# A change to a kernel

A Trainium2 kernel in Tile for eight cores. Each change is traced through the code before it is run; then its result is given, and at the end why.

## The inputs

From the reference program:

~~~python
kernel_name = 'mk_recurrent_d1_jaxref_r8_5b6736'
_drawn_inputs = setup_float32
def setup_float32(seed: int=0):
    np.random.seed(seed)
    _w = jnp.asarray
    def _L0_attn_setup():
        import jax, jax.numpy as jnp
        import numpy as np
        N_HEAD = 16
        PAGE_SIZE = 32
        ROPE_THETA = 10000.0
        def _rope_tables(T, D, dtype):
            inv = 1.0 / ROPE_THETA ** (np.arange(0, D, 2, dtype=np.float32) / D)
            ang = np.outer(np.arange(T, dtype=np.float32), inv)
            return (jnp.asarray(np.cos(ang), dtype), jnp.asarray(np.sin(ang), dtype))
        def _apply_rope(x, cos, sin):
            x1 = x[..., 0::2]
            x2 = x[..., 1::2]
            c = cos[None, :, None, :]
            s = sin[None, :, None, :]
            out = jnp.stack([x1 * c - x2 * s, x1 * s + x2 * c], axis=-1)
            return out.reshape(x.shape)
        key = jax.random.key(0)
        ks = jax.random.split(key, 6)
        B, T, E = (2, 256, 128)
        L = E // 2
        sc = lambda fan: 1.0 / np.sqrt(fan)
        return {'x': jax.random.normal(ks[0], (B, T, E), jnp.float32), 'wq': jax.random.normal(ks[1], (E, E), jnp.float32) * sc(E), 'w_down': jax.random.normal(ks[2], (E, L), jnp.float32) * sc(E), 'wk_up': jax.random.normal(ks[3], (L, E), jnp.float32) * sc(L), 'wv_up': jax.random.normal(ks[4], (L, E), jnp.float32) * sc(L), 'wo': jax.random.normal(ks[5], (E, E), jnp.float32) * sc(E)}
    _L0_attn_in = _L0_attn_setup()
    def _L0_ffn_setup():
        import jax, jax.numpy as jnp
        import numpy as np
        B, F, D, H, E, K = (4, 256, 128, 256, 8, 2)
        key = jax.random.key(0)
        ks = jax.random.split(key, 9)
        sc = lambda k, shape, fan_in: jax.random.normal(k, shape, jnp.float32) * fan_in ** (-0.5)
        return {'x': jax.random.normal(ks[0], (B, F, D), jnp.float32), 'rw1': sc(ks[1], (D, D), D), 'rb1': jnp.zeros((D,), jnp.float32), 'rw2': sc(ks[2], (D, E), D), 'rb2': jnp.zeros((E,), jnp.float32), 'ew1': sc(ks[3], (E, D, H), D), 'eb1': jnp.zeros((E, H), jnp.float32), 'ew2': sc(ks[4], (E, H, D), H), 'eb2': jnp.zeros((E, D), jnp.float32)}
    _L0_ffn_in = _L0_ffn_setup()
    _d = {'L0_attn_x': _L0_attn_in['x'], 'L0_attn_wq': _L0_attn_in['wq'], 'L0_attn_w_down': _L0_attn_in['w_down'], 'L0_attn_wk_up': _L0_attn_in['wk_up'], 'L0_attn_wv_up': _L0_attn_in['wv_up'], 'L0_attn_wo': _L0_attn_in['wo'], 'L0_ffn_rw1': _L0_ffn_in['rw1'], 'L0_ffn_rb1': _L0_ffn_in['rb1'], 'L0_ffn_rw2': _L0_ffn_in['rw2'], 'L0_ffn_rb2': _L0_ffn_in['rb2'], 'L0_ffn_ew1': _L0_ffn_in['ew1'], 'L0_ffn_eb1': _L0_ffn_in['eb1'], 'L0_ffn_ew2': _L0_ffn_in['ew2'], 'L0_ffn_eb2': _L0_ffn_in['eb2']}
    _x0 = _d['L0_attn_x']
    _d['L0_attn_x'] = jax.random.normal(jax.random.fold_in(jax.random.key(0), 1), (8, 512, 128), dtype=_x0.dtype)
    del _x0
    return _d
def setup_float32(seed=0):
    import zlib
    import numpy as np
    out = dict(_drawn_inputs(seed))
    spreads = {'L0_ffn_rb1': (0.0, 0.65),
     'L0_ffn_rb2': (0.0, 0.52),
     'L0_ffn_eb1': (0.0, 0.8),
     'L0_ffn_eb2': (0.0, 0.8)}
    factors = {}
    for name, (base, spread) in spreads.items():
        noise = np.random.default_rng([zlib.crc32(name.encode()), seed]).standard_normal(out[name].shape)
        drawn = base * np.exp(spread * noise) if base else spread * noise
        out[name] = jnp.asarray(drawn.astype(out[name].dtype))
    for name, factor in factors.items():
        out[name] = (out[name] * factor).astype(out[name].dtype)
    return out
def setup_inputs():
    return {k: jnp.asarray(v).astype(jnp.bfloat16) for k, v in setup_float32(0).items()}
~~~

## The kernel

This version passes the check below.

~~~python
from contextlib import ExitStack
import ml_dtypes
import numpy as np
from concourse import bass, masks, mybir
from concourse.replica_groups import get_dma_mask_from_physical, logical_to_physical_core_id
F32 = mybir.dt.float32
BF16 = mybir.dt.bfloat16
I32 = mybir.dt.int32
U32 = mybir.dt.uint32
ACT = mybir.ActivationFunctionType
ALU = mybir.AluOpType
AX = mybir.AxisListType
ENG = mybir.EngineType
T, E, H, D = 512, 128, 16, 8
L = 64
NE, HID = 8, 256
NT = T // 128
PAGE = 32
BIG = 1.0e30
EPS = 1e-5
SCALE = float(1.0 / np.sqrt(8.0))
SAFE = 75.0
FULL = [list(range(8))]
POOL_KZ = (8, 9, 10, 11, 12, 13, 14, 15)
def input_shard_spec():
    return {"L0_attn_x": (("core_a", "core_b", "hbm"), None, None)}
def _tables():
    bf = ml_dtypes.bfloat16
    inv = 1.0 / 10000.0 ** (np.arange(0, D, 2, dtype=np.float32) / D)
    ang = np.outer(np.arange(T, dtype=np.float32), inv)
    cos, sin = np.cos(ang), np.sin(ang)
    f = np.arange(128)
    pair = (f % D) // 2
    ropec = cos[:, pair].T
    ropes = sin[:, pair].T * np.where(f % 2 == 0, -1.0, 1.0)[:, None]
    rope = np.concatenate([ropec, ropes], axis=1)
    page = np.arange(T) // PAGE
    ext = np.zeros((128, 2, T), np.float32)
    hmask = np.zeros((128, H), np.float32)
    for half, base in ((0, 64), (1, 0)):
        ext[base:base + 8, 0] = 1.0
        for p in range(16):
            ext[base + 8 + p, 0] = page == p
            ext[base + 8 + p, 1] = np.where(page < p, -BIG, 0.0)
        for j in range(8):
            h = half * 8 + j
            hmask[h * 8:h * 8 + 8, h] = 1.0
            hmask[base + j, h] = 1.0
            hmask[base + 8:base + 24, h] = 1.0
    bo = np.zeros((128, H), np.float32)
    bo[f, f // D] = 1.0
    small = np.concatenate([hmask, bo, np.tile(np.arange(8, dtype=np.float32), (128, 1))], axis=1)
    return rope.astype(bf), ext.reshape(128, 2 * T).astype(bf), small.astype(np.float32)
def kernel(tc, ins, outs):
    nc = tc.nc
    out = outs[0]
    g = {k.replace("L0_attn_", "").replace("L0_ffn_", "f_"): v for k, v in ins.items()}
    rope_d, ext_d, small_d = [nc.inline_tensor(t, name=n) for t, n in zip(_tables(), ("c_rope", "c_ext", "c_small"))]
    V, S, P, G = nc.vector, nc.scalar, nc.gpsimd, nc.tensor
    with tc.sbuf_pool(name="cst", bufs=1) as cst, \
            tc.sbuf_pool(name="pp", bufs=4) as pp, \
            tc.sbuf_pool(name="wk", bufs=2) as wk, \
            tc.psum_pool(name="psA", bufs=1) as psA, \
            tc.psum_pool(name="psY", bufs=1) as psY, \
            tc.psum_pool(name="psV", bufs=2) as psV:
        def sb(shape, dt, name):
            return cst.tile(shape, dt, name=name)
        recv = [sb([64, 7, 2, 128], BF16, f"recv{i}") for i in range(NT)]
        with ExitStack() as late, tc.manual_schedule(engines={ENG.PE, ENG.Activation, ENG.DVE, ENG.Pool, ENG.SP}):
            x_sb = sb([128, NT, E], BF16, "x_sb")
            xs = g["x"][0].rearrange("(j p) e -> p j e", p=128)
            nc.sync.dma_start(out=x_sb[:, 0:2], in_=xs[:, 0:2])
            S.dma_start(out=x_sb[:, 2:4], in_=xs[:, 2:4])
            wd = sb([128, L], BF16, "wd")
            nc.sync.dma_start(out=wd[:], in_=g["w_down"][:, :])
            rw1 = sb([128, 128], BF16, "rw1")
            nc.sync.dma_start(out=rw1[:], in_=g["f_rw1"][:, :])
            ew1 = [sb([128, 2, HID], BF16, f"ew1_{i}") for i in range(4)]
            def ld_ew1(i, eng):
                eng.dma_start(out=ew1[i][:], in_=g["f_ew1"][2 * i:2 * i + 2].rearrange("e d h -> d e h"))
            ld_ew1(0, S)
            wkv = sb([64, 2, 128], BF16, "wkv")
            nc.sync.dma_start(out=wkv[:, 0], in_=g["wk_up"][:, :])
            rope = sb([128, 2, T], BF16, "rope")
            nc.sync.dma_start(out=rope[:], in_=rope_d[:, :].rearrange("p (c t) -> p c t", c=2))
            nc.sync.dma_start(out=wkv[:, 1], in_=g["wv_up"][:, :])
            wq = sb([128, 128], BF16, "wq")
            nc.sync.dma_start(out=wq[:], in_=g["wq"][:, :])
            for i in (1, 2, 3):
                ld_ew1(i, nc.sync)
            kq = sb([128, 4, T], BF16, "kq")
            kx = (kq[:, 0], kq[:, 2])
            qx = (kq[:, 1], kq[:, 3])
            fr = (slice(0, 64), slice(64, 128))
            extv = ext_d[:, :].rearrange("p (c t) -> p c t", c=2)
            nc.sync.dma_start(out=kq[64:128, 0:2], in_=extv[64:128])
            nc.sync.dma_start(out=kq[0:64, 2:4], in_=extv[0:64])
            ew2 = [sb([128, 4, 2, 128], BF16, f"ew2_{i}") for i in range(2)]
            for i in range(2):
                nc.sync.dma_start(out=ew2[i][:], in_=g["f_ew2"][4 * i:4 * i + 4].rearrange("e (c p) d -> p e c d", p=128))
            eb2 = sb([NE, 128], BF16, "eb2")
            nc.sync.dma_start(out=eb2[:], in_=g["f_eb2"][:, :])
            wo = sb([128, 128], BF16, "wo")
            nc.sync.dma_start(out=wo[:], in_=g["wo"][:, :])
            x_pm = sb([128, NT, E], BF16, "x_pm")
            for b in range(2):
                nc.sync.dma_start(out=x_pm[64 * b:64 * b + 64], in_=g["x"][0].rearrange("(j a b) e -> b a j e", a=64, b=2)[b])
            ident = sb([128, 128], BF16, "ident")
            masks.make_identity(nc, ident[:])
            bias_in = sb([17, 128], BF16, "bias_in")
            P.dma_start(out=bias_in[0:16], in_=g["f_eb1"][:, :].rearrange("e (c p) -> (e c) p", p=128))
            P.dma_start(out=bias_in[16:17], in_=g["f_rb1"][:].rearrange("(o p) -> o p", o=1))
            rw2 = sb([128, NE], BF16, "rw2")
            P.dma_start(out=rw2[:], in_=g["f_rw2"][:, :])
            rb2 = sb([128, NE], BF16, "rb2")
            P.dma_start(out=rb2[:], in_=g["f_rb2"][:].partition_broadcast(128))
            small = sb([128, 40], F32, "small")
            P.dma_start(out=small[:], in_=small_d[:, :])
            hmask = small[:, 0:16]
            bo = small[:, 16:32]
            iota8 = small[:, 32:40]
            wz = sb([128, T], BF16, "wz")
            epsb = sb([128, 1], F32, "epsb")
            scr = sb([128, 1], F32, "scr")
            V.memset(wz[:], 0.0)
            V.memset(epsb[:], EPS)
            for r in recv[0:2]:
                V.memset(r[:], 0.0)
            wt = psY.tile([128, T], F32, name="warm", tag="y")
            def filler(n=1, w=T):
                for _ in range(n):
                    G.matmul(wt[:, 0:w], wz[:, 0:128], wz[:, 0:w], start=True, stop=True)
            filler(5)
            xn = sb([128, NT, E], BF16, "xn")
            stats = sb([128, NT, 6], F32, "stats")
            mv = sb([128, NT, 2], F32, "mv")
            rstd = sb([128, NT], F32, "rstd")
            xnT = sb([128, T], BF16, "xnT")
            tps = [psV.tile([128, 2, 128], BF16, name="tp", tag="v") for _ in range(2)]
            def ln_stats(hf):
                for j in (2 * hf, 2 * hf + 1):
                    V.bn_stats(out=stats[:, j], in_=x_sb[:, j])
                for j in (2 * hf, 2 * hf + 1):
                    V.bn_aggr(out=mv[:, j], in_=stats[:, j])
                sl = slice(2 * hf, 2 * hf + 2)
                S.activation(rstd[:, sl], mv[:, sl, 1], ACT.Sqrt, bias=epsb[:])
            def ln_apply(hf):
                sl = slice(2 * hf, 2 * hf + 2)
                V.reciprocal(rstd[:, sl], rstd[:, sl])
                for j in (2 * hf, 2 * hf + 1):
                    V.tensor_scalar(xn[:, j], x_sb[:, j], mv[:, j, 0:1], rstd[:, j:j + 1], ALU.subtract, ALU.mult)
                for j in (2 * hf, 2 * hf + 1):
                    G.transpose(tps[hf][:, j - 2 * hf], xn[:, j], ident[:])
            with tc.psum_pool(name="psI", bufs=3) as psI:
                ln_stats(0)
                wdp = psI.tile([64, 128], BF16, name="wdp", tag="i")
                G.transpose(wdp[:], wd[:], ident[:])
                wdT = sb([64, 128], BF16, "wdT")
                S.copy(wdT[:], wdp[:])
                filler(2)
                ln_stats(1)
                wcp = psI.tile([128, 128], F32, name="wcp", tag="i")
                G.matmul(wcp[:], wdT[:], wkv[:, 0], start=True, stop=True)
                wkvc = sb([128, 2, 128], BF16, "wkvc")
                filler(1, 128)
                S.activation(scr[:], epsb[:], ACT.Silu)
                S.copy(wkvc[:, 0], wcp[:])
                ln_apply(0)
                filler(1, 256)
                ln_apply(1)
                filler(1, 256)
                btp = psI.tile([128, 17], BF16, name="btp", tag="i")
                G.transpose(btp[:], bias_in[:], ident[0:17, 0:17])
                for hf in range(2):
                    V.tensor_copy(xnT[:, 256 * hf:256 * hf + 256], tps[hf][:].rearrange("p a b -> p (a b)"))
                bT = sb([128, 17], F32, "bT")
                V.tensor_copy(bT[:], btp[:])
            wqs = sb([128, 64, 2], BF16, "wqs")
            wks = sb([128, 64, 2], BF16, "wks")
            def swap(dst, src):
                sv = src.rearrange("p (i two) -> p i two", two=2)
                P.tensor_copy(dst[:, :, 0], sv[:, :, 1])
                P.tensor_copy(dst[:, :, 1], sv[:, :, 0])
            rh = sb([128, T], BF16, "rh")
            hT = [sb([128, 2, T], BF16, f"hT{e}") for e in range(NE)]
            Pz = sb([128, 2, 8, 128], BF16, "Pz")
            xnTd = sb([128, 8, 2, 64], BF16, "xnTd")
            vrep = sb([128, 8, 8, 2, D + 1], BF16, "vrep")
            kz = sb([128, 8, 8, 2, 64], BF16, "kz")
            amax = sb([128, 2], F32, "amax")
            gate = sb([128, NT, NE], F32, "gate")
            gt2 = sb([128, NT, NE], F32, "gt2")
            gbf = sb([128, NT, NE], BF16, "gbf")
            gT = sb([NE, T], BF16, "gT")
            gB = sb([128, NE, T], BF16, "gB")
            gd = nc.dram_tensor("gates_rows", [NE, T], BF16)
            rt = {}
            def rot_mm(w, wt_, which):
                p = psV.tile([128, T], F32, name="p", tag="v")
                G.matmul(p[:], wt_, xnT[:], start=True, stop=True)
                t = wk.tile([128, T], BF16, name=f"t{which}")
                rt[w, which] = (p, t)
            def rot_mul(w, which):
                p, t = rt[w, which]
                V.tensor_mul(t[:], p[:], rope[:, which])
            def rot_max(w):
                V.tensor_reduce(amax[:, w:w + 1], rt[w, 0][0][:], AX.X, ALU.max, apply_absolute_value=True)
            def rot_add(w):
                (_, t1), (_, t2) = rt[w, 0], rt[w, 1]
                V.tensor_add(kq[fr[0], w], t1[fr[0]], t2[fr[0]])
            def rot_add_pool(w):
                (_, t1), (_, t2) = rt[w, 0], rt[w, 1]
                P.tensor_add(kq[fr[1], 2 + w], t1[fr[1]], t2[fr[1]])
            def kzmul(h):
                eng = P if h in POOL_KZ else V
                eng.tensor_scalar(kz[:, h // 2, :, h % 2], kx[h // 8].rearrange("p (c k) -> p c k", k=64), hmask[:, h:h + 1], None, ALU.mult)
            with tc.psum_pool(name="psF", bufs=4) as psF:
                rps = psV.tile([128, T], F32, name="rps", tag="v")
                G.matmul(rps[:], rw1[:], xnT[:], start=True, stop=True)
                def ffn1(e):
                    ps = [psF.tile([128, T], F32, name="ffps", tag="f") for _ in range(2)]
                    for c in range(2):
                        G.matmul(ps[c][:], ew1[e // 2][:, e % 2, 128 * c:128 * c + 128], xnT[:], start=True, stop=True)
                    for c in range(2):
                        S.activation(hT[e][:, c], ps[c][:], ACT.Silu, bias=bT[:, 2 * e + c:2 * e + c + 1])
                S.activation(rh[:], rps[:], ACT.Silu, bias=bT[:, 16:17])
                P.memset(vrep[:], 0.0)
                P.memset(vrep[0:64, :, :, 0, D:D + 1], 1.0)
                P.memset(vrep[64:128, :, :, 1, D:D + 1], 1.0)
                swap(wks, wkvc[:, 0])
                swap(wqs, wq[:])
                P.memset(Pz[:, :, :, 0:64], 0.0)
                for hh in range(2):
                    P.tensor_copy(xnTd[:, :, hh], xnT[:].rearrange("p (c k) -> p c k", k=64))
                rot_mm(0, wkvc[:, 0], 0)
                ffn1(0)
                rot_mm(0, wks[:].rearrange("p a b -> p (a b)"), 1)
                rot_mul(0, 0)
                lgp = psA.tile([128, NT, NE], F32, name="lgp", tag="a")
                for j in range(NT):
                    G.matmul(lgp[:, j], rh[:, 128 * j:128 * j + 128], rw2[:], start=True, stop=True)
                lg = sb([128, NT, NE], F32, "lg")
                V.tensor_tensor(lg[:], lgp[:], rb2[:].unsqueeze(1).to_broadcast([128, NT, NE]), ALU.add)
                ffn1(1)
                mx = sb([128, NT, 8], F32, "mx")
                mi = sb([128, NT, 8], U32, "mi")
                dd = sb([128, NT], F32, "dd")
                mif = sb([128, NT, 2], F32, "mif")
                w01 = sb([128, NT, 2], F32, "w01")
                for j in range(NT):
                    V.max(mx[:, j], lg[:, j])
                V.tensor_sub(dd[:], mx[:, :, 0], mx[:, :, 1])
                for j in range(NT):
                    V.max_index(mi[:, j], mx[:, j], lg[:, j])
                V.tensor_copy(mif[:], mi[:, :, 0:2])
                S.activation(dd[:], dd[:], ACT.Tanh, scale=0.5)
                P.tensor_scalar(w01[:, :, 0], dd[:], 0.5, 0.5, ALU.mult, ALU.add)
                P.tensor_scalar(w01[:, :, 1], dd[:], -0.5, 0.5, ALU.mult, ALU.add)
                rot_mul(0, 1)
                for k, dst in ((0, gate), (1, gt2)):
                    V.tensor_tensor(dst[:], iota8.unsqueeze(1).to_broadcast([128, NT, NE]), mif[:, :, k:k + 1].to_broadcast([128, NT, NE]), ALU.is_equal)
                for k, dst in ((0, gate), (1, gt2)):
                    P.tensor_mul(dst[:], dst[:], w01[:, :, k:k + 1].to_broadcast([128, NT, NE]))
                P.tensor_add(gbf[:], gate[:], gt2[:])
                rot_add_pool(0)
                for r in recv[2:4]:
                    P.memset(r[:], 0.0)
                rot_max(0)
                rot_add(0)
                wcp2 = psA.tile([128, 128], F32, name="wcp2", tag="a")
                G.matmul(wcp2[:], wdT[:], wkv[:, 1], start=True, stop=True)
                V.tensor_copy(wkvc[:, 1], wcp2[:])
                ffn1(2)
                filler()
                ffn1(3)
                rot_mm(1, wqs[:].rearrange("p a b -> p (a b)"), 1)
                ffn1(4)
                rot_mm(1, wq[:], 0)
                gtp = psA.tile([NE, NT, 128], BF16, name="gtp", tag="a")
                for j in range(NT):
                    G.transpose(gtp[:, j], gbf[:, j], ident[:])
                V.tensor_copy(gT[:], gtp[:].rearrange("e j t -> e (j t)"))
                yps = psY.tile([128, T], F32, name="yps", tag="y")
                G.matmul(yps[:], ident[:], xnT[:], start=True, stop=False)
                nc.sync.dma_start(out=gd[:, :], in_=gT[:])
                for e2 in range(4):
                    nc.sync.dma_start(out=gB[:, 2 * e2:2 * e2 + 2], in_=gd[2 * e2:2 * e2 + 2, :].partition_broadcast(128))
                rot_mul(1, 1)
                rot_mul(1, 0)
                rot_add_pool(1)
                rot_max(1)
                sq = sb([128, 2], F32, "sq")
                V.tensor_mul(sq[:], amax[:], amax[:])
                rot_add(1)
                G.matmul(yps[:], eb2[:], gT[:], start=False, stop=False)
                vr = [psV.tile([128, 4, 128], F32, name="vr", tag="v") for _ in range(2)]
                def vrep_mm(c4):
                    for c in range(4):
                        G.matmul(vr[c4][:, c], xnTd[:, 4 * c4 + c].rearrange("p a b -> p (a b)"), wkvc[:, 1], start=True, stop=True)
                def vrep_out(c4):
                    for hh in range(2):
                        rows = slice(64 * hh, 64 * hh + 64)
                        V.tensor_copy(vrep[rows, 4 * c4:4 * c4 + 4, :, hh, 0:D], vr[c4][rows].rearrange("p c (g two d) -> p c g two d", two=2, d=D)[:, :, :, hh])
                ffn1(5)
                ffn1(6)
                bps = psA.tile([1, 2, H], F32, name="bps", tag="a")
                for w in range(2):
                    G.matmul(bps[:, w], sq[:, w:w + 1], bo, start=True, stop=True)
                vrep_mm(0)
                vrep_mm(1)
                bsb = sb([1, 2, H], F32, "bsb")
                bpr = sb([1, H], F32, "bpr")
                bmx = sb([1, 1], F32, "bmx")
                flag = sb([1, 1], I32, "flag")
                kzmul(0)
                V.tensor_copy(bsb[:], bps[:])
                kzmul(1)
                V.tensor_mul(bpr[:], bsb[:, 0], bsb[:, 1])
                kzmul(2)
                V.tensor_reduce(bmx[:], bpr[:], AX.X, ALU.max)
                kzmul(3)
                V.tensor_scalar(flag[:], bmx[:], float((SAFE / SCALE) ** 2), None, ALU.is_le)
                for h in POOL_KZ:
                    kzmul(h)
                ffn1(7)
                for _ in range(2):
                    G.matmul(yps[:], wz[:, 0:128], wz[:], start=False, stop=False)
            def gating(e):
                V.tensor_mul(hT[e][:], hT[e][:], gB[:, e].unsqueeze(1).to_broadcast([128, 2, T]))
            def ffn2(e, cs=(0, 1)):
                for c in cs:
                    G.matmul(yps[:], ew2[e // 4][:, e % 4, c], hT[e][:, c], start=False, stop=(e == NE - 1 and c == 1))
            cc = late.enter_context(tc.collective(replica_groups=FULL, shared_outs=[r[:] for r in recv], sems=NT))
            with tc.psum_pool(name="psS", bufs=2) as psS:
                safe = nc.values_load(flag[:], min_val=0, max_val=1)
                with tc.If(safe < 1):
                    mt = sb([128, NT, 128], BF16, "mt")
                    V.memset(mt[:], 0.0)
                    for h2 in range(8):
                        half, base = h2 // 4, 64 * (1 - h2 // 4)
                        km = [wk.tile([128, T], BF16, name=f"km{u}") for u in range(2)]
                        for u in range(2):
                            V.tensor_scalar(km[u][:], kx[half], hmask[:, 2 * h2 + u:2 * h2 + u + 1], None, ALU.mult)
                        for j in range(NT):
                            ps = psS.tile([128, 2, T], F32, name="mxps", tag="s")
                            for u in range(2):
                                G.matmul(ps[:, u], qx[half][:, 128 * j:128 * j + 128], km[u][:], start=True, stop=True)
                            c0 = base + (2 * h2) % 8
                            V.tensor_reduce(mt[:, j, c0:c0 + 2], ps[:], AX.X, ALU.max, negate=True)
                    mtp = psA.tile([128, NT, 128], BF16, name="mtp", tag="a")
                    for j in range(NT):
                        G.transpose(mtp[:, j], mt[:, j], ident[:])
                    for i, base in ((0, 64), (1, 0)):
                        V.tensor_copy(qx[i][base:base + 8], mtp[base:base + 8].rearrange("p a b -> p (a b)"))
                wo2 = sb([128, 128], BF16, "wo2")
                P.tensor_scalar(wo2[:], wo[:], 0.5, None, ALU.mult)
                units = []
                blocks = [(qb, gi, c) for gi in range(8) for qb in (3, 2) for c in range(2 * qb + 1)]
                units += [("b", blocks[c0:c0 + 8]) for c0 in range(0, len(blocks), 8)]
                units += [("h", [(qb, gi, 2 * qb + 1) for qb in (3, 2) for gi in range(8)])]
                for qb in (1, 0):
                    blocks = [(qb, gi, c) for c in range(2 * qb + 1) for gi in range(8)]
                    units += [("b", blocks[c0:c0 + 8]) for c0 in range(0, len(blocks), 8)]
                    units += [("h", [(qb, gi, 2 * qb + 1) for gi in range(8)])]
                def scores(u):
                    kind, blocks = u
                    n, off = (128, 0) if kind == "b" else (64, 64)
                    sc = psS.tile([128, len(blocks), n], F32, name="sc", tag="s")
                    for i, (qb, gi, c) in enumerate(blocks):
                        G.matmul(sc[:, i], kz[:, gi, c].rearrange("p a b -> p (a b)"), qx[gi // 4][:, 128 * qb + off:128 * qb + 128], start=True, stop=True)
                    return sc
                pzi = [0]
                def softexp(u, sc):
                    kind, blocks = u
                    if kind == "b":
                        pt = pp.tile([128, 8, 128], BF16, name="P")
                        S.activation(pt[:], sc[:], ACT.Exp, scale=SCALE)
                        return [pt[:, i] for i in range(8)]
                    n = len(blocks) // 8
                    k = pzi[0] % 2
                    pzi[0] += n
                    dst = Pz[:, k:k + n].rearrange("p a g q -> p (a g) q")
                    S.activation(dst[:, :, 64:128], sc[:], ACT.Exp, scale=SCALE)
                    return [Pz[:, k + i // 8, i % 8] for i in range(len(blocks))]
                avs = {}
                def attend(u, pts):
                    done = []
                    for (qb, gi, c), pt in zip(u[1], pts):
                        if qb not in avs:
                            avs[qb] = psV.tile([128, H, D + 1], F32, name="av", tag="v")
                            G.matmul(avs[qb][:].rearrange("p h d -> p (h d)"), wz[:, 0:128], wz[:, 0:H * (D + 1)], start=True, stop=False)
                        last = c == 2 * qb + 1 and gi == 7
                        G.matmul(avs[qb][:, 2 * gi:2 * gi + 2].rearrange("p h d -> p (h d)"), pt, vrep[:, c, gi].rearrange("p h d -> p (h d)"), start=False, stop=last)
                        if last:
                            done.append(qb)
                    return done
                Gs = sb([128, NT, 128], BF16, "Gs")
                def tail_a(qb, av):
                    rec = wk.tile([128, H], F32, name="rec")
                    V.reciprocal(rec[:], av[:, :, D])
                    at = wk.tile([128, H, D], BF16, name="at")
                    V.tensor_tensor(at[:], av[:, :, 0:D], rec[:].unsqueeze(2).to_broadcast([128, H, D]), ALU.mult)
                    return at
                def tail_b(at):
                    atp = psA.tile([128, 128], BF16, name="atp", tag="a")
                    G.transpose(atp[:], at[:].rearrange("p h d -> p (h d)"), ident[:])
                    atT = wk.tile([128, 128], BF16, name="atT")
                    V.tensor_copy(atT[:].rearrange("p (b a) -> p a b", b=2), atp[:].rearrange("p (a b) -> p a b", b=2))
                    return atT
                ots = [sb([128, 128], BF16, f"ot{qb}") for qb in range(NT)]
                def tail_c(qb, atT):
                    sp = psY.tile([128, 128], F32, name="sp", tag="y")
                    G.matmul(sp[:], atT[:], wo2[:], start=True, stop=True)
                    ob = wk.tile([128, 128], F32, name="ob")
                    V.tensor_mul(ob[:], sp[:], Gs[:, qb])
                    V.tensor_add(ots[qb][:], ob[:], x_pm[:, qb])
                sched = {}
                def at_step(i, f):
                    sched.setdefault(i, []).append(f)
                box = {}
                def g_tanh():
                    th = sb([128, T], F32, "th")
                    S.activation(th[:], yps[:], ACT.Tanh, scale=0.5)
                    gt = sb([128, T], BF16, "gt")
                    def even_odd(t, b):
                        return t[:].rearrange("p (j a b) -> p b j a", j=NT, b=2)[:, b]
                    for b in range(2):
                        V.scalar_tensor_tensor(gt[:].rearrange("p (j b a) -> p b j a", j=NT, b=2)[:, b], even_odd(th, b), 1.0, even_odd(yps, b), ALU.add, ALU.mult)
                    box["gt"] = gt
                def g_back():
                    gps = psA.tile([128, NT, 128], BF16, name="gps", tag="a")
                    for j in range(NT):
                        G.transpose(gps[:, j], box["gt"][:, 128 * j:128 * j + 128], ident[:])
                    V.tensor_copy(Gs[:], gps[:])
                for c4 in range(2):
                    vrep_out(c4)
                for e in range(3):
                    gating(e)
                kzmul(4)
                kzmul(5)
                gating(3)
                kzmul(6)
                kzmul(7)
                for e in range(4, NE):
                    gating(e)
                tiles = {0: scores(units[0]), 1: scores(units[1])}
                ffn2(0)
                todo = [(e, c) for e in range(1, NE) for c in range(2)]
                where = [0, 1, 2, 3, 3, 4, 5, 5, 6, 7, 7, 8, 9, 9]
                for k, (e, c) in zip(where, todo):
                    at_step(k, lambda e=e, c=c: ffn2(e, (c,)))
                at_step(10, g_tanh)
                post = {12: [g_back]}
                n = len(units)
                def bstep(qb, at):
                    box[qb] = tail_b(at)
                plan = {3: ((13, 0), (14, 0)), 2: ((13, 1), (14, 1)), 1: ((17, 0), (17, 0))}
                for i, u in enumerate(units):
                    pts = softexp(u, tiles.pop(i))
                    if i + 2 < n:
                        tiles[i + 2] = scores(units[i + 2])
                    for f in sched.get(i, []):
                        f()
                    done = attend(u, pts)
                    for f in post.get(i, []):
                        f()
                    for qb in done:
                        at = tail_a(qb, avs[qb])
                        if i == n - 1:
                            bstep(qb, at)
                            tail_c(qb, box[qb])
                            continue
                        (bi, bp), (ci, cp) = plan[qb]
                        (post if bp else sched).setdefault(bi, []).append(lambda qb=qb, at=at: bstep(qb, at))
                        (post if cp else sched).setdefault(ci, []).append(lambda qb=qb: tail_c(qb, box[qb]))
            for arm in tc.SwitchCoreId([ENG.Pool], n=128):
                rank = arm.logical % 8
                base = arm.logical - rank
                root = logical_to_physical_core_id(base)
                if rank:
                    mask = get_dma_mask_from_physical(arm.pa.phys, root)
                    for qi, qb in enumerate((3, 2, 1, 0)):
                        for b in range(2):
                            cc.remote_dma(recv[qb][:, rank - 1, b], ots[qb][64 * b:64 * b + 64], remote_sem=cc.sems[qi], pid=root % 8, routing_id=arm.pa.rid, dma_engine_mask=mask)
                else:
                    total = 2 * sum(get_dma_mask_from_physical(logical_to_physical_core_id(base + r), root).bit_count() for r in range(1, 8))
                    cc.wait_entry_barrier(synchronizes=[r[:] for r in recv])
                    for qi, qb in enumerate((3, 2, 1, 0)):
                        cc.wait_inc(cc.sems[qi], total, acquire=[recv[qb][:]])
            for qb in (3, 2, 1, 0):
                rows = slice(128 * qb, 128 * qb + 128)
                for b in range(2):
                    S.dma_start(out=out[0, rows, :].rearrange("(a b) f -> b a f", b=2)[b], in_=ots[qb][64 * b:64 * b + 64])
                nc.sync.dma_start(out=out[1:8, rows, :].rearrange("r (a b) f -> a r (b f)", b=2), in_=recv[qb][:].rearrange("a r b f -> a r (b f)"))
~~~

## The check

Each version is built for the chip and then run in the instruction-level simulator with its race detector on. The run must end, and the outputs must be finite and agree with the reference within bounds. A version can fail by a data race, a semaphore race, a deadlock, NaN or inf, wrong values, a read of memory that it has not written, or a refusal by the build. The simulator fills memory that was never written with NaN and refuses most reads of bytes that still belong to an earlier tile. Tile gives a tile its slot at its first write; tiles of one tag take their slots in the order in which the code first writes them, while other ready work may be reordered; a deadlock over slots is found when the kernel is built. The race detector takes semaphore waits and drains, with what follows from them, as order. Queue order serves between TensorE's matmuls and transposes, except in the row-tile case below; on another engine it does not order a compute instruction's write after an earlier compute instruction's read, whatever the distance. It also counts as data races, when nothing orders them, two engines on one PSUM bank and 32-partition quadrant, reads included; two matmuls from different row tiles of one tiling mode into one bank and quadrant; and two Pool instructions in which different Q7 cores both read or both write the same 16 partitions, the cores being counted from each operand's start partition. A wait on an engine's compute instruction covers its earlier compute instructions. Most reads of SBUF or PSUM bytes last written under another tensor's name are refused, padding included.

## Change 1, to the kernel above

~~~diff
--- before.py
+++ after.py
@@ -65,7 +65,7 @@
             tc.psum_pool(name="psV", bufs=2) as psV:
         def sb(shape, dt, name):
             return cst.tile(shape, dt, name=name)
-        recv = [sb([64, 7, 2, 128], BF16, f"recv{i}") for i in range(NT)]
+        recv = [sb([64, 8, 2, 128], BF16, f"recv{i}") for i in range(NT)]
         with ExitStack() as late, tc.manual_schedule(engines={ENG.PE, ENG.Activation, ENG.DVE, ENG.Pool, ENG.SP}):
             x_sb = sb([128, NT, E], BF16, "x_sb")
             xs = g["x"][0].rearrange("(j p) e -> p j e", p=128)
@@ -124,8 +124,6 @@
             scr = sb([128, 1], F32, "scr")
             V.memset(wz[:], 0.0)
             V.memset(epsb[:], EPS)
-            for r in recv[0:2]:
-                V.memset(r[:], 0.0)
             wt = psY.tile([128, T], F32, name="warm", tag="y")
             def filler(n=1, w=T):
                 for _ in range(n):
@@ -193,7 +191,6 @@
             gbf = sb([128, NT, NE], BF16, "gbf")
             gT = sb([NE, T], BF16, "gT")
             gB = sb([128, NE, T], BF16, "gB")
-            gd = nc.dram_tensor("gates_rows", [NE, T], BF16)
             rt = {}
             def rot_mm(w, wt_, which):
                 p = psV.tile([128, T], F32, name="p", tag="v")
@@ -263,28 +260,27 @@
                     P.tensor_mul(dst[:], dst[:], w01[:, :, k:k + 1].to_broadcast([128, NT, NE]))
                 P.tensor_add(gbf[:], gate[:], gt2[:])
                 rot_add_pool(0)
-                for r in recv[2:4]:
-                    P.memset(r[:], 0.0)
                 rot_max(0)
                 rot_add(0)
-                wcp2 = psA.tile([128, 128], F32, name="wcp2", tag="a")
-                G.matmul(wcp2[:], wdT[:], wkv[:, 1], start=True, stop=True)
-                V.tensor_copy(wkvc[:, 1], wcp2[:])
                 ffn1(2)
                 filler()
                 ffn1(3)
-                rot_mm(1, wqs[:].rearrange("p a b -> p (a b)"), 1)
-                ffn1(4)
-                rot_mm(1, wq[:], 0)
                 gtp = psA.tile([NE, NT, 128], BF16, name="gtp", tag="a")
                 for j in range(NT):
                     G.transpose(gtp[:, j], gbf[:, j], ident[:])
                 V.tensor_copy(gT[:], gtp[:].rearrange("e j t -> e (j t)"))
+                for e in range(NE):
+                    nc.sync.dma_start(out=gB[:, e], in_=gT[e:e + 1, :].unsqueeze(1).to_broadcast([1, 128, T]))
+                for h in range(3):
+                    kzmul(h)
+                rot_mm(1, wqs[:].rearrange("p a b -> p (a b)"), 1)
+                ffn1(4)
+                rot_mm(1, wq[:], 0)
+                wcp2 = psA.tile([128, 128], F32, name="wcp2", tag="a")
+                G.matmul(wcp2[:], wdT[:], wkv[:, 1], start=True, stop=True)
+                V.tensor_copy(wkvc[:, 1], wcp2[:])
                 yps = psY.tile([128, T], F32, name="yps", tag="y")
                 G.matmul(yps[:], ident[:], xnT[:], start=True, stop=False)
-                nc.sync.dma_start(out=gd[:, :], in_=gT[:])
-                for e2 in range(4):
-                    nc.sync.dma_start(out=gB[:, 2 * e2:2 * e2 + 2], in_=gd[2 * e2:2 * e2 + 2, :].partition_broadcast(128))
                 rot_mul(1, 1)
                 rot_mul(1, 0)
                 rot_add_pool(1)
@@ -301,6 +297,11 @@
                     for hh in range(2):
                         rows = slice(64 * hh, 64 * hh + 64)
                         V.tensor_copy(vrep[rows, 4 * c4:4 * c4 + 4, :, hh, 0:D], vr[c4][rows].rearrange("p c (g two d) -> p c g two d", two=2, d=D)[:, :, :, hh])
+                def gating(e):
+                    V.tensor_mul(hT[e][:], hT[e][:], gB[:, e].unsqueeze(1).to_broadcast([128, 2, T]))
+                def ffn2(e, cs=(0, 1)):
+                    for c in cs:
+                        G.matmul(yps[:], ew2[e // 4][:, e % 4, c], hT[e][:, c], start=False, stop=(e == NE - 1 and c == 1))
                 ffn1(5)
                 ffn1(6)
                 bps = psA.tile([1, 2, H], F32, name="bps", tag="a")
@@ -312,24 +313,17 @@
                 bpr = sb([1, H], F32, "bpr")
                 bmx = sb([1, 1], F32, "bmx")
                 flag = sb([1, 1], I32, "flag")
-                kzmul(0)
                 V.tensor_copy(bsb[:], bps[:])
-                kzmul(1)
                 V.tensor_mul(bpr[:], bsb[:, 0], bsb[:, 1])
-                kzmul(2)
                 V.tensor_reduce(bmx[:], bpr[:], AX.X, ALU.max)
                 kzmul(3)
                 V.tensor_scalar(flag[:], bmx[:], float((SAFE / SCALE) ** 2), None, ALU.is_le)
                 for h in POOL_KZ:
                     kzmul(h)
                 ffn1(7)
-                for _ in range(2):
-                    G.matmul(yps[:], wz[:, 0:128], wz[:], start=False, stop=False)
-            def gating(e):
-                V.tensor_mul(hT[e][:], hT[e][:], gB[:, e].unsqueeze(1).to_broadcast([128, 2, T]))
-            def ffn2(e, cs=(0, 1)):
-                for c in cs:
-                    G.matmul(yps[:], ew2[e // 4][:, e % 4, c], hT[e][:, c], start=False, stop=(e == NE - 1 and c == 1))
+                gating(0)
+                gating(1)
+                ffn2(0)
             cc = late.enter_context(tc.collective(replica_groups=FULL, shared_outs=[r[:] for r in recv], sems=NT))
             with tc.psum_pool(name="psS", bufs=2) as psS:
                 safe = nc.values_load(flag[:], min_val=0, max_val=1)
@@ -358,10 +352,9 @@
                 blocks = [(qb, gi, c) for gi in range(8) for qb in (3, 2) for c in range(2 * qb + 1)]
                 units += [("b", blocks[c0:c0 + 8]) for c0 in range(0, len(blocks), 8)]
                 units += [("h", [(qb, gi, 2 * qb + 1) for qb in (3, 2) for gi in range(8)])]
-                for qb in (1, 0):
-                    blocks = [(qb, gi, c) for c in range(2 * qb + 1) for gi in range(8)]
-                    units += [("b", blocks[c0:c0 + 8]) for c0 in range(0, len(blocks), 8)]
-                    units += [("h", [(qb, gi, 2 * qb + 1) for gi in range(8)])]
+                units += [("b", [(0, gi, 0) for gi in range(8)])]
+                units += [("h", [(qb, gi, 2 * qb + 1) for qb in (0, 1) for gi in range(8)])]
+                units += [("b", [(1, gi, c) for gi in range(8)]) for c in range(3)]
                 def scores(u):
                     kind, blocks = u
                     n, off = (128, 0) if kind == "b" else (64, 64)
@@ -389,7 +382,7 @@
                         if qb not in avs:
                             avs[qb] = psV.tile([128, H, D + 1], F32, name="av", tag="v")
                             G.matmul(avs[qb][:].rearrange("p h d -> p (h d)"), wz[:, 0:128], wz[:, 0:H * (D + 1)], start=True, stop=False)
-                        last = c == 2 * qb + 1 and gi == 7
+                        last = gi == 7 and c == (2 if qb == 1 else 2 * qb + 1)
                         G.matmul(avs[qb][:, 2 * gi:2 * gi + 2].rearrange("p h d -> p (h d)"), pt, vrep[:, c, gi].rearrange("p h d -> p (h d)"), start=False, stop=last)
                         if last:
                             done.append(qb)
@@ -434,8 +427,7 @@
                     V.tensor_copy(Gs[:], gps[:])
                 for c4 in range(2):
                     vrep_out(c4)
-                for e in range(3):
-                    gating(e)
+                gating(2)
                 kzmul(4)
                 kzmul(5)
                 gating(3)
@@ -443,18 +435,20 @@
                 kzmul(7)
                 for e in range(4, NE):
                     gating(e)
-                tiles = {0: scores(units[0]), 1: scores(units[1])}
-                ffn2(0)
-                todo = [(e, c) for e in range(1, NE) for c in range(2)]
-                where = [0, 1, 2, 3, 3, 4, 5, 5, 6, 7, 7, 8, 9, 9]
+                tiles = {0: scores(units[0])}
+                ffn2(1)
+                tiles[1] = scores(units[1])
+                ffn2(2)
+                todo = [(e, c) for e in range(3, NE) for c in range(2)]
+                where = [1, 2, 3, 4, 5, 6, 7, 8, 9, 10]
                 for k, (e, c) in zip(where, todo):
                     at_step(k, lambda e=e, c=c: ffn2(e, (c,)))
-                at_step(10, g_tanh)
+                at_step(11, g_tanh)
                 post = {12: [g_back]}
                 n = len(units)
                 def bstep(qb, at):
                     box[qb] = tail_b(at)
-                plan = {3: ((13, 0), (14, 0)), 2: ((13, 1), (14, 1)), 1: ((17, 0), (17, 0))}
+                plan = {3: ((13, 1), (14, 1)), 2: ((14, 1), (15, 1)), 0: ((15, 1), (16, 1))}
                 for i, u in enumerate(units):
                     pts = softexp(u, tiles.pop(i))
                     if i + 2 < n:
@@ -477,18 +471,15 @@
                 rank = arm.logical % 8
                 base = arm.logical - rank
                 root = logical_to_physical_core_id(base)
-                if rank:
-                    mask = get_dma_mask_from_physical(arm.pa.phys, root)
-                    for qi, qb in enumerate((3, 2, 1, 0)):
-                        for b in range(2):
-                            cc.remote_dma(recv[qb][:, rank - 1, b], ots[qb][64 * b:64 * b + 64], remote_sem=cc.sems[qi], pid=root % 8, routing_id=arm.pa.rid, dma_engine_mask=mask)
-                else:
-                    total = 2 * sum(get_dma_mask_from_physical(logical_to_physical_core_id(base + r), root).bit_count() for r in range(1, 8))
+                mask = get_dma_mask_from_physical(arm.pa.phys, root)
+                for qi, qb in enumerate((3, 2, 0, 1)):
+                    for b in range(2):
+                        cc.remote_dma(recv[qb][:, rank, b], ots[qb][64 * b:64 * b + 64], remote_sem=cc.sems[qi], pid=root % 8, routing_id=arm.pa.rid, dma_engine_mask=mask)
+                if not rank:
+                    total = 2 * sum(get_dma_mask_from_physical(logical_to_physical_core_id(base + r), root).bit_count() for r in range(8))
                     cc.wait_entry_barrier(synchronizes=[r[:] for r in recv])
-                    for qi, qb in enumerate((3, 2, 1, 0)):
+                    for qi, qb in enumerate((3, 2, 0, 1)):
                         cc.wait_inc(cc.sems[qi], total, acquire=[recv[qb][:]])
-            for qb in (3, 2, 1, 0):
-                rows = slice(128 * qb, 128 * qb + 128)
-                for b in range(2):
-                    S.dma_start(out=out[0, rows, :].rearrange("(a b) f -> b a f", b=2)[b], in_=ots[qb][64 * b:64 * b + 64])
-                nc.sync.dma_start(out=out[1:8, rows, :].rearrange("r (a b) f -> a r (b f)", b=2), in_=recv[qb][:].rearrange("a r b f -> a r (b f)"))
+            for qb in (3, 2, 0, 1):
+                rows = out[:, 128 * qb:128 * qb + 128, :]
+                nc.sync.dma_start(out=rows.rearrange("r (a b) f -> a r (b f)", b=2), in_=recv[qb][:].rearrange("a r b f -> a r (b f)"))
~~~

### Trace

1. The diff, hunk by hunk.
- `recv` grows from `[64, 7, 2, 128]` to `[64, 8, 2, 128]`, four tiles in `cst`.
- `V.memset(r[:], 0.0)` for `recv[0:2]` goes.
- `gd`, the DRAM gates buffer, goes.
- `P.memset(r[:], 0.0)` for `recv[2:4]` goes; `gtp` moves ahead of `wcp2` (tag "a"); `gB` is filled by eight broadcasts from `gT`; `kzmul(0..2)` move up.
- `gating` and `ffn2` are defined earlier; `gating(0)`, `gating(1)`, `ffn2(0)` enter the psF scope; two zero matmuls into `yps` go.
- `units`, `last`, `where`, `plan` and the prologue are re-timed.
- Rank 0 now sends to its own slot; sends use `rank`, `total` covers `range(8)`.
- The output is one DMA per qb from all eight slots; the local `ots` stores go.

2. Space. A `recv` tile goes from 7\*2\*128\*2 = 3584 to 4096 bytes per partition, 2 KiB over four tiles. `gB` is unchanged. Growth is small.

3. Gates. `gT[e:e + 1, :].unsqueeze(1).to_broadcast([1, 128, T])` has one partition, a step-0 dim of 128, then 512 elements. The Trainium skill (DMA page) allows a source to repeat and takes partitions from dim 0 alone, here one partition. The destination `gB[:, e]` is [128, 512]. Element counts agree at 65536. The ranks differ (3 against 2); whether the builder compares ranks is not printed. `V.tensor_copy(gT[:], ...)` is emitted before the loop, so the bytes exist and Tile tracks the dependency. Values match the old `gd` path.

4. Tag "a" on one bank: `lgp`, `gtp`, `wcp2`, `bps`, `mtp` (in the If), `gps`, `atp`. Is any held past the next first write? `lgp` is read by the `lg` add, `gtp` by the `gT` copy, `wcp2` by the `wkvc[:, 1]` copy, all emitted before the successor. `vrep_mm` reads `wkvc[:, 1]` later. This closes.

5. `kzmul(0..2)` read `kx[0] = kq[:, 0]`. Rows 0-63 come from `rot_add(0)`, now just above; rows 64-127 from the `extv` load. `kz` is first written there. No missing producer.

6. Does the early `gating(0)` on VectorE deadlock? It waits for the `gB` DMA, which waits for `gT`, which waits for PE's transposes and Pool's `gbf`; all sit earlier on their queues. PE then reaches `ffn2(0)` after `ffn1(7)`, and the psF slots are freed by Silu on ScalarE, which does not wait on gating. No cycle.

7. The `yps` group. `ident` matmul start=True, then `eb2`, `ffn2(0)`, `ffn2(1)`, `ffn2(2)`, then ten scheduled pairs. `todo` holds 5\*2 = 10 entries and `where` ten steps 1..10, so (7, 1) lands at 10 with stop=True. `g_tanh` is at 11, `g_back` after unit 12. No expert is lost; the removed `wz` matmuls added zero.

8. Units by hand. gi × (7 + 5) = 96 blocks give units 0..11; 12 is "h" for qb 3, 2; 13 is "b" for qb 0, c=0; 14 is "h" for qb 0, 1; 15, 16, 17 are qb 1, c = 0, 1, 2. n = 18. Coverage: qb 1 has c = 0, 1, 2 and 3 (the half); qb 0 has 0 and 1. Complete. `last` for qb 1 is c=2, gi=7, in unit 17; for qb 0 it is c=1, gi=7, in unit 14.

9. Pz. Unit 12: k=0, n=2, pzi=2. Unit 14: k=0, n=2, both halves. Indices `k + i // 8` run 0..1, in range. Unit 14's score tile is 16\*64\*4 = 4096 bytes, two banks; psS is four banks, with psA 1, psY 1, psV 2: eight.

10. psV slots. `avs[3]` and `avs[2]` are both taken in unit 0 and read by `tail_a` after unit 12. `avs[0]` is first written in unit 13, `avs[1]` mid-unit 14, each after a reader emitted earlier. Each opens with a full-width start=True matmul in its own bank. This closes.

11. Tails. Unit 12 done = [3, 2]: post[13] = transpose 3; post[14] = tail_c 3, transpose 2; post[15] = tail_c 2, then (added at unit 14) transpose 0; post[16] = tail_c 0. qb 1 ends at i = 17 = n - 1. All four `ots` are written. `wk` has two slots per tag: `at` for qb 0 is first written after transpose 3 of post[13]. `sp` (tag "y") follows `g_tanh`'s reads of `yps`.

12. Root's counts. Each rank sends two DMAs per qb; `total = 2 * sum(... for r in range(8))` now includes root's own mask bits, and root does send to slot 0. The order (3, 2, 0, 1) is the same in send and wait, so `cc.sems[qi]` pairs with the right `recv[qb]`. Slot `rank` maps to `out[r]`, both eight long. Whether a mask for a core to itself, and a self-send ahead of `cc.wait_entry_barrier`, are accepted is decided by unseen builder code.

13. Who writes `recv` on ranks 1..7? `cc.remote_dma(recv[qb][:, rank, b], ..., pid=root % 8, ...)` lands on the root core only. The two memsets were the only local writers, and both are gone. `shared_outs` names the tiles for the collective; nothing printed makes it store bytes.

14. Who reads `recv` there? The last loop is outside the core switch, so every core runs `nc.sync.dma_start(out=rows..., in_=recv[qb]...)`. On rank 3, for example, all eight slots of `recv[3]` are 64\*8\*256 elements that no instruction wrote. In the passing code the seven slots held zeros on these cores, and slot 0 of the output came from `ots`. On root all eight slots are written and acquired by `wait_inc`.

15. Does anything close this? No `if` on rank guards the final loop, and `wait_inc` runs only under `if not rank`. The bytes are the simulator's NaN fill, and seven cores copy them to `out`. The values compared must come from root, since the passing code leaves zeros on the others; whether the finite test covers the other seven outputs is not printed. The check as worded fails a kernel that reads what it has not written.

16. Ranking. The scheduling, PSUM and semaphore totals close in steps 4 to 12. The unwritten `recv` on seven cores is certain on every schedule, and it should surface as NaN carried into an output. Behind it, only as possible, stand a builder refusal of the self-send and of the rank-3 broadcast source. The forecast is NaN; a pass remains possible if only root's output is examined.

Verdict before the run: it produces NaN or inf (chance of passing: 35 in 100).

### Result

The version read memory that it had not written, or went out of bounds.

~~~text
concourse.bass_interp.WorkerFailure: Worker process crashed during simulation: 6 (exit code 1)
Worker 6 raised RuntimeError: Attempt to read data for sbuf tensor recv3_115 (id: 9) accessed memory that's uninitialized
~~~

## Trying a fix

Steps 13 to 15 found this fault. Worker 6 is a non-root core, and `recv3_115` is `recv[3]`, the first tile the final loop stores. A repair must fill all four tiles on every core before the collective; the two removed memset loops did that.

~~~diff
--- before.py
+++ after.py
@@ -125,4 +125,6 @@
             V.memset(wz[:], 0.0)
             V.memset(epsb[:], EPS)
+            for r in recv[0:2]:
+                V.memset(r[:], 0.0)
             wt = psY.tile([128, T], F32, name="warm", tag="y")
             def filler(n=1, w=T):
@@ -261,4 +263,6 @@
                 P.tensor_add(gbf[:], gate[:], gt2[:])
                 rot_add_pool(0)
+                for r in recv[2:4]:
+                    P.memset(r[:], 0.0)
                 rot_max(0)
                 rot_add(0)
~~~

Each memset covers all eight slots, so the seven other cores store zeros and root's slots are overwritten by the sends. The memsets stand ahead of the collective that names these tiles, as in the passing kernel, and add no space. The remaining risk is root's send to itself, placed before `cc.wait_entry_barrier`: its write must be ordered after root's memset, and its count must match `total`. A pass is likely. Chance of passing: 82 in 100.

The patched version passed the check.

The pass confirms that defined `recv` bytes on every core cure the refused read, and that root's self-send and its `total` are accepted; the patched version was not run on a chip. The patch gives up the removal of the two memset loops, while the eight slots, the `gT` broadcasts and the re-timing stay. The fills could also stand elsewhere before the collective, for instance beside `P.memset(vrep[:], 0.0)`. The two hunks were only tested together. The sentence before the patch that a repair must fill all four tiles on every core is too strict: root needs no fill, since the sends write its eight slots before it reads them, and it is the other seven cores whose reads need written bytes.

## Why change 1 failed

The deciding rule is the check's refusal of a read of memory that the version has not written; it applies to each core's own copy of `recv`. Before the change the memsets gave every core zeros in the seven slots, and `out[0]` came from `ots`. On a chip the DMA would copy whatever bytes SBUF holds to seven cores' outputs; the comparison does not rest on those outputs, since the patched version passes with zeros there.

The trace in hindsight. The trace found the cause, in steps 13 and 14, but the predicted symptom was not the one reported.

Step 15 is false in "seven cores copy them to `out`": the simulator refused the read itself, so no NaN was carried. Step 16 repeats this with "it should surface as NaN carried into an output". Its "a pass remains possible if only root's output is examined" is false too: the refusal falls on a non-root core's read, whatever outputs are compared.

Step 15's claim that compared values "must come from root" is borne out: the patched version passes although its other seven cores store only zeros. The doubts in steps 3 and 12, over the broadcast source and the root's self-send, are settled: the patched version keeps both.

To carry over. When a change removes a memset from a buffer filled by remote sends, check, for each core that reads it, who wrote those bytes there: a send to one root fills only the root's copy. A DMA from an SBUF tile after the core switch runs on every core, and the simulator refuses it at the first unwritten read, before any NaN reaches an output.
